# A change to a kernel

A Trainium2 kernel in raw Bass. Each change is traced through the code before it is run; then its result is given, and at the end why.

## The inputs

From the reference program:

~~~python
kernel_name = 'mk_decoder_preln_d2_seqx_r8_a91ad9'
~~~

The reference program's inputs, by name, type and shape:

~~~text
x: float32 [4, 256, 256]
itok_BxS_13_99985: int32 [4, 256]
ctx_2048: float32 [4, 256, 256]
L0_attn_Wq: float32 [256, 256]
L0_attn_bq: float32 [256]
L0_attn_Wk: float32 [64, 256]
L0_attn_bk: float32 [64]
L0_attn_Wv: float32 [64, 256]
L0_attn_bv: float32 [64]
L0_attn_Wo: float32 [256, 256]
L0_attn_bo: float32 [256]
L0_ffn_gate_w: float32 [8, 256]
L0_ffn_w1: float32 [8, 256, 352]
L0_ffn_w2: float32 [8, 176, 256]
L0_ffn_sw1: float32 [176, 256]
L0_ffn_sw2: float32 [176, 256]
L0_ffn_sw3: float32 [256, 176]
L1_attn_in_proj_w: float32 [2112, 256]
L1_attn_conv1d_weight: float32 [1536, 1, 4]
L1_attn_conv1d_bias: float32 [1536]
L1_attn_z_bias: float32 [512]
L1_attn_D: float32 [64]
L1_attn_out_proj_w: float32 [256, 512]
L1_ffn_gate_weight: float32 [8, 256]
L1_ffn_gate_up_weights: float32 [8, 352, 256]
L1_ffn_down_weights: float32 [8, 256, 176]
L1_ffn_shared_gate_up: float32 [704, 256]
L1_ffn_shared_down: float32 [256, 352]
~~~

## The kernel

This version passes the check below. Parts that the changes do not touch are left out, as marked.

~~~python
from contextlib import ExitStack
import numpy as np
import concourse.bass as bass
from concourse import mybir
ALU = mybir.AluOpType
ACT = mybir.ActivationFunctionType
AX = mybir.AxisListType
F32 = mybir.dt.float32
F32R = mybir.dt.float32r
BF16 = mybir.dt.bfloat16
I32 = mybir.dt.int32
U32 = mybir.dt.uint32
P = 128
B, L, D = 4, 256, 256
TOK = B * L
NT = L // P
KD = D // P
# ... lines 18 to 37 left out
DI, NS, NG, NV = 512, 64, 8, 64
PV = DI // NV
CONV = DI + 2 * NG * NS
CT = CONV // P
KS = 4
NB = 12
HG = 4
NHG = NV // HG
PAIRS = CT // 2
BESIDE_C = 8
FIRST_PAIRS = 9
FIRST_SPLITS = (8, 11)
# ... lines 50 to 59 stand in the diff
def schedule(stages):
    steps = []
    after = {s: stages[i + 1] if i + 1 < len(stages) else None for i, s in enumerate(stages)}
# ... lines 63 to 70 left out
        turn(stages[0], b)
    late, last_norm = [], []
    beside_c = BESIDE_C if "D" in stages and stages[stages.index("D") - 1:stages.index("D")] == "C" else 0
# ... lines 74 to 80 stand in the diff
        steps.append(("th", "D", divmod(m, PAIRS)))
        steps.append(("silu", "D", divmod(m, PAIRS)))
    for s in stages:
        steps.append(("switch", s, 0))
        nxt = after[s]
# ... lines 86 to 152 left out
        elif s in "CF":
            for hf in range(2):
# ... lines 155 to 182 left out
                for b in (2 * hf, 2 * hf + 1):
                    norm(s, b)
                    late.append((nxt, b))
        elif s == "D":
            if not beside_c:
                steps.append(("d_init", s, 0))
            while late:
                turn(*late.pop(0))
            steps.append(("dt_in", s, 0))
            chain = ["dt", "acum", "at", "ddt"]
            for m in range(beside_c, FIRST_PAIRS):
                din(m)
# ... lines 195 to 239 stand in the diff
                        norm(s, b - 1)
                    if b > 1:
                        turn(nxt, b - 2)
            turn(nxt, B - 2)
# ... lines 244 to 250 stand in the diff
        if kind in ("lt", "m_t", "gate", "cw_t", "dt_in", "at", "dy_t"):
            fill("T", kind, s, i)
        if kind == "dz":
            fill("V", kind, s, i)
        if kind == "acum":
# ... lines 256 to 278 left out
        if kind == "moe" and i[1] < SHARED[s] + ROUTED:
            fill("G", kind, s, *i)
            if i[1] >= SHARED[s]:
                fill("W", kind, s, *i)
        if kind == "b_y":
            fill("Y", s, i)
        if kind == "moe_y":
# ... lines 286 to 301 stand in the diff
            fill("T", kind, s, i)
        if kind == "state" and i % 2 == 1:
            for par in range(2):
                fill("V", kind, s, i, par)
        if kind == "dy":
            fill("V", kind, s, i)
    return at
def decoder(nc, A, out, stages="ABCDEF"):
    steps = schedule(stages)
    at = number(steps)
    with ExitStack() as ctx:
# ... lines 313 to 315 left out
            return ctx.enter_context(nc.psum_tensor(name, [P, 512], F32))
        def sem(name):
            return ctx.enter_context(nc.semaphore(name))
# ... lines 319 to 324 stand in the diff
        CW = bank[4]
        Y = bank[5:7]
        x = sb("x", [P, B * NT, D])
# ... lines 328 to 334 left out
        ident = sb("ident", [P, P])
# ... lines 336 to 361 left out
        win = sb("win", [P, KD, CONV + DI + NV])
        wout = sb("wout", [P, DI // P, D])
# ... lines 364 to 373 left out
        sb("before", [P, BEFORE])
# ... lines 375 to 411 left out
        xs = cut(2 * CT * L).rearrange("p (c i t) -> p c i t", c=2, i=CT)
        zt = cut(DI)
        zs = cut(2 * DI).rearrange("p (c n) -> p c n", c=2)
        NU = B * NT
        ddt = cut(NU * NV)
# ... lines 417 to 427 left out
        Xt = cut(2 * DI).rearrange("p (c n) -> p c n", c=2)
        Bt = cut(DI)
# ... lines 430 to 432 left out
        NM = 8
        M4 = cut(4 * 512).rearrange("p (c n) -> p c n", c=4)
        M = [M4[:, c, :] if c < 4 else early[:, (c - 4) * 512:(c - 3) * 512] for c in range(NM)]
        stt = cut(NG // 2 * NS).rearrange("p (g n) -> p g n", g=NG // 2)
        yo = cut(DI)
        yf = cut(DI)
        yfT = ys.rearrange("p (k q) -> p k q", k=DI // P)
        t_a, t_abs, t_u, t_1u = M[0:4]
        t_max, t_rest = yf, yo
        def sems(names):
            return [sem(n) for n in names.split()]
        x_in, const_in, attn_in, ctx_in, tok_in, gate_in, mix_in, hot_in = sems(
            "x_in const_in attn_in ctx_in tok_in gate_in mix_in hot_in")
        w_in = [sem(f"w_in{i}") for i in range(NW)]
        wh_ready, wl_ready, ah_ready, al_ready, x_split = sems("wh_ready wl_ready ah_ready al_ready x_split")
        w_used, stored, init = sems("w_used stored init")
# ... lines 449 to 454 stand in the diff
            "qk_ready v_copied parts_ready q_stacked stack_ready")
        mp_ready, m_landed, pv_used, attn_added = sems(
            "mp_ready m_landed pv_used attn_added")
        mask_ready, xm_dve, xm_pool, hm_dve, hm_pool, s_ready = sems("mask_ready xm_dve xm_pool hm_dve hm_pool s_ready")
        gsub_ready, gexp_ready, cwp_ready = sems("gsub_ready gexp_ready cwp_ready")
        raw_cleared, conv_done, tanh_ready, xs_ready = sems("raw_cleared conv_done tanh_ready xs_ready")
        z_tanh, halved = sems("z_tanh halved")
        zs_ready, nab_ready, u_ready, w_ready, ln_ready, dt_ready = sems(
            "zs_ready nab_ready u_ready w_ready ln_ready dt_ready")
        ap_ready, decin_ready, dec_ready = sems("ap_ready decin_ready dec_ready")
        rows_landed = [sem(f"rows_landed{i}") for i in range(2)]
        xsp_ready = sem("xsp_ready")
        du_ready, xd_ready, m_ready, m_used, yf_ready = sems("du_ready xd_ready m_ready m_used yf_ready")
# ... lines 468 to 470 left out
        beside_c = sum(k[0] == "din" for k in at["T"])
# ... lines 472 to 483 left out
        def xnT_of(s):
            return xnT[:, turned.index(s) % 2]
# ... lines 486 to 515 left out
        def _(sp):
            for b in range(B):
                sp.dma_start(x[:, NT * b:NT * b + NT, :], x_v[:, NT * b:NT * b + NT, :]).then_inc(x_in, 16)
            for dst, name in ((ident, "ident"), (identb, "identb"), (masks, "masks"), (maskt, "maskt")):
                sp.dma_start(dst[:, :], A[name]).then_inc(const_in, 16)
            for dst, name in ((wqkv, "wqkv"), (wo, "wo"), (rope, "rope")):
                sp.dma_start(dst[:, :, :], A[name]).then_inc(attn_in, 16)
            sp.dma_start(bqkv[:, :], row("bqkv", 384)).then_inc(attn_in, 16)
            sp.dma_start(bo[:, :], row("bo", D)).then_inc(attn_in, 16)
            sp.dma_start(tok32, row("tok", TOK)).then_inc(tok_in, 16)
            sp.dma_start(ctxT[:, :, :, :], A["ctxT"]).then_inc(ctx_in, 16)
            sp.dma_start(ctxn[:, :, :], ctx_v).then_inc(ctx_in, 16)
            sp.dma_start(gatew[:, :, :, :], A["gatew"]).then_inc(gate_in, 16)
            sp.dma_start(iota[:, :], A["iota"]).then_inc(gate_in, 16)
            sp.dma_start(sel[:, :, :], A["sel"]).then_inc(gate_in, 16)
            sp.dma_start(win[:, :, :], A["win"]).then_inc(mix_in, 16)
            sp.dma_start(wout[:, :, :], A["wout"]).then_inc(mix_in, 16)
            sp.dma_start(convw[:, :, :], A["convw"]).then_inc(mix_in, 16)
            sp.dma_start(zb[:, :], row("zb", DI)).then_inc(mix_in, 16)
            sp.dma_start(dskip[:, :], row("dskip", NV)).then_inc(mix_in, 16)
            sp.dma_start(tri[:, :, :], A["tri"]).then_inc(mix_in, 16)
            for kind, s, i in steps:
                if kind == "m_t":
                    k = attn_index(s, i)
                    sp.wait_ge(t_read, at["T"]["m_t", s, i] + 1)
                    if k >= 2:
                        sp.wait_ge(pv_used, 8 * (k - 1))
# ... lines 543 to 545 left out
                elif kind == "switch" and s == "D":
                    if first[s]:
                        sp.wait_ge(*previous(s))
                    sp.wait_ge(attn_in, 80)
                    sp.wait_ge(ctx_in, 32)
                    sp.dma_start(rows_s[3:RR, :, :, :], A["onehot"]).then_inc(hot_in, 16)
                    sp.dma_start(rows_z[0:3, :, :], A["ones3"]).then_inc(hot_in, 16)
                elif kind == "moe" and i[1] < SHARED[s] + ROUTED:
                    k = at["G"]["moe", s, i[0], i[1]] - g_other(s)
                    if k >= NW:
                        sp.wait_ge(wl_ready, k - NW + 1)
                    sp.dma_start(wmoe[:, k % NW, :], A["w" + s][i[1]]).then_inc(w_in[k % NW], 16)
                elif kind == "at":
# ... lines 559 to 565 stand in the diff
                                         ).then_inc(rows_landed[half], 16)
                        sp.dma_start(rows_z[3:3 + 3 * HG, gs_, :], nAT[:, half, :]).then_inc(rows_landed[half], 16)
            for landed, loads in ((x_in, 4), (tok_in, 1), (const_in, 4), (attn_in, 5), (ctx_in, 2), (gate_in, 3), (mix_in, 6)):
                sp.wait_ge(landed, 16 * loads)
            for b in range(B):
                sp.wait_ge(*added(stages[-1], b))
                sp.dma_start(out_v[:, NT * b:NT * b + NT, :], x[:, NT * b:NT * b + NT, :]).then_inc(stored, 16)
            sp.wait_ge(stored, 16 * B)
        @block.gpsimd
        def _(pool):
# ... lines 576 to 582 left out
            for kind, s, i in steps:
# ... lines 584 to 587 left out
                elif kind == "switch" and s in "AE":
                    if first[s]:
                        pool.wait_ge(*previous(s))
                    pool.wait_ge(rstd_ready, B * (first[s] + 1) - (s == "E" and "D" in first))
# ... lines 592 to 620 left out
                elif kind == "lt" and s in "CF":
                    pool.wait_ge(t_read, at["T"]["lt", s, i] + 1)
# ... lines 623 to 627 left out
                    g.tensor_tensor(xl[:, :, cols], xnT_of(s)[:, :, cols], xh[:, :, cols], ALU.subtract).then_inc(x_split, 1)
# ... lines 629 to 632 left out
                elif kind == "b_mask":
                    pool.wait_ge(mask_ready, E0 - 2)
                    pool.wait_ge(t_read, at["T"]["lt", s, 2 * i + 1] + 1)
# ... lines 636 to 645 left out
                elif kind == "d_init":
                    before_d(pool)
                    g.memset(raw[:, :, :, 0:KS - 1], 0.0).then_inc(raw_cleared, 1)
# ... lines 649 to 652 left out
                elif kind == "dt":
                    pool.wait_ge(t_read, at["T"]["dt_in", s, i] + 1)
# ... lines 655 to 658 left out
                    g.tensor_scalar(t_1u, t_u, 1.0, None, ALU.add).then_inc(w_ready, 1)
                    pool.wait_ge(w_ready, 1)
                    link(g.tensor_scalar(t_rest, t_1u, -1.0, None, ALU.add))
# ... lines 662 to 670 stand in the diff
                    if i >= 2:
                        pool.wait_ge(m_used, NHG * (i - 1))
                    x5 = Xt[:, c, :].rearrange("p (j g q w) -> p g j q w", j=HG, g=HG, w=PV)
# ... lines 674 to 676 left out
                    g.tensor_tensor(Du[:, c, :].rearrange("p (h w) -> p h w", w=PV),
                                    Xt[:, c, :].rearrange("p (h w) -> p h w", w=PV),
                                    ddt[:, i * NV:(i + 1) * NV].unsqueeze(2).to_broadcast([P, NV, PV]), ALU.mult).then_inc(du_ready, 1)
                    if c == 0:
                        pool.wait_ge(dec_ready, 1)
                        if i:
                            pool.wait_ge(t_full, at["T"]["state", s, i - 2] + 1)
# ... lines 684 to 687 left out
        def _(act):
# ... lines 689 to 697 left out
            for kind, s, i in steps:
                if kind == "switch":
                    start(s)
                elif kind == "lt":
                    act.wait_ge(t_full, at["T"]["lt", s, i] + 1)
                    a.copy(xnT_of(s)[:, :, i * L:(i + 1) * L], T[:, :].rearrange("p (k q) -> p k q", k=KD)
                           ).then_inc(t_read, 1)
                elif kind == "stack_t":
# ... lines 706 to 708 left out
                    for t in range(NT):
                        for j in (0, 2):
                            n = at["A"]["stack_t", s, i, t, j]
                            act.wait_ge(a_full, n + 1)
# ... lines 713 to 737 left out
                elif kind == "o_t" and s == "A":
                    act.wait_ge(t_full, at["T"]["o_t", s, i] + 1)
                    if i:
                        act.wait_ge(v_full, at["V"]["o", s, i - 1] + 1)
                    a.copy(yT[:, :, :], T[:, :].rearrange("p (k q) -> p k q", k=KD)).then_inc(t_read, 1)
# ... lines 743 to 749 left out
                elif kind == "gate":
                    act.wait_ge(t_full, at["T"]["gate", s, i] + 1)
# ... lines 752 to 754 left out
                    a.copy(lg[:, :, :], T[:, 0:TH * NE].rearrange("p (t e) -> p t e", t=TH)).then_inc(t_read, 1)
                    act.wait_ge(gsub_ready, h + 1)
                    a.activation(g2[:, :, :], g1[:, :, :], ACT.Exp).then_inc(gexp_ready, 1)
                elif kind == "cw_t":
                    act.wait_ge(t_full, at["T"]["cw_t", s, i] + 1)
# ... lines 760 to 762 left out
                    a.copy(cwT[:, :], T[:, :].bitcast(BF16)[0:3 * NE, 0:HALF]).then_inc(t_read, 1)
# ... lines 764 to 769 left out
                elif kind == "w_split":
# ... lines 771 to 774 left out
                    a.copy(wh[:, w % NS_, :], wmoe[:, w % NW, :]).then_inc(wh_ready, 1)
                elif kind == "a_split":
# ... lines 777 to 780 left out
                        act.wait_ge(g_read, n + 1)
                    else:
                        act.wait_ge(cw_read, at["W"]["moe", s, hf, j] + 1)
# ... lines 784 to 799 stand in the diff
                    if b >= 2:
                        act.wait_ge(v_read, at["V"]["state", s, NT * (b - 2) + 1, 1] + 1)
                    pair = bk[:, :].rearrange("p (i t) -> p i t", i=2)
                    for h in range(2):
                        ct = 2 * j + h
                        a.activation(xs[:, b % 2, ct, :], pair[:, h, :], ACT.Identity,
                                     bias=convw[:, ct, KS:KS + 1], scale=convw[:, ct, KS - 1:KS])
                    a.copy(raw[:, m % NRAW, :, KS - 1:], pair).then_inc(read, 1)
                elif kind == "th":
                    b, j = i
                    m = b * (CT // 2) + j
                    act.wait_ge(conv_done, (KS - 1) * (m + 1))
                    if m < beside_c:
                        half = xs[:, b % 2, 2 * j:2 * j + 2, :]
                        a.activation(half, half, ACT.Silu, scale=2.0).then_inc(xs_ready, 1)
                        continue
                    a.activation(raw[:, m % NRAW, :, KS - 1:], xs[:, b % 2, 2 * j:2 * j + 2, :], ACT.Tanh
                                 ).then_inc(tanh_ready, 1)
# ... lines 818 to 824 stand in the diff
                    a.activation(zs[:, i % 2, :], zt[:, :], ACT.Tanh).then_inc(z_tanh, 1)
                elif kind == "dt":
                    act.wait_ge(nab_ready, 1)
                    a.activation(t_u, t_abs, ACT.Exp, scale=-1.0).then_inc(u_ready, 1)
# ... lines 829 to 832 left out
                    a.activation(t_1u, t_abs, ACT.Exp, scale=-1.0).then_inc(ln_ready, 1)
                elif kind == "acum":
                    for k, t in ((0, t_a), (1, t_u)):
                        act.wait_ge(t_full, at["T"]["acum", s, k] + 1)
# ... lines 837 to 843 stand in the diff
                        act.wait_ge(rows_landed[1], 16 * 5 * i)
# ... lines 845 to 883 stand in the diff
                    a.copy(yfT[:, :, :], T[:, :].rearrange("p (k q) -> p k q", k=DI // P)).then_inc(t_read, 1)
        @block.tensor
        def _(pe):
            mm = nc.tensor.matmul
            tr = nc.tensor.transpose
            def t_bank(*key):
                if at["T"][key]:
                    pe.wait_ge(t_read, at["T"][key])
                return T
# ... lines 893 to 897 left out
            def a_bank(*key):
                n = at["A"][key]
                if n >= 3:
                    pe.wait_ge(a_read, n - 2)
                return AR[n % 3]
            def o_bank(*key):
                n = at["O"][key]
# ... lines 905 to 910 stand in the diff
                    bk = o_bank("ssd", s, u)
                    pe.wait_ge(xsp_ready, u + 1)
                pe.wait_ge(m_ready, k + 1)
                bk = O[at["O"]["ssd", s, u] % 2]
                quarter, h = divmod(hg, HG)
                for j in range(HG):
                    ins = mm(bk[j * 32:(j + 1) * 32, quarter * P:(quarter + 1) * P],
                             xsp[u % 2][:, quarter, h, j, :, :].rearrange("p q w -> p (q w)"),
                             M[k % NM][:, j * P:(j + 1) * P], start=(h == 0), stop=(h == HG - 1), skip_group_check=True)
                ins.then_inc(m_used, 1)
            pe.wait_ge(const_in, 64)
            for kind, s, i in steps:
                if kind == "switch":
# ... lines 924 to 930 stand in the diff
                                pe.wait_ge(read, done)
                    if s == "A":
                        pe.wait_ge(attn_in, 80)
# ... lines 934 to 939 left out
                elif kind == "lt":
# ... lines 941 to 947 left out
                    ins.then_inc(t_full, 1)
                elif kind == "qkv_mm" and s == "A":
                    i, t = i
                    pe.wait_ge(t_read, at["T"]["lt", s, i] + 1)
# ... lines 952 to 955 left out
                    ins.then_inc(v_full, 1)
                elif kind == "stack_t":
                    kk = attn_index(s, i)
                    for t in range(NT):
                        pe.wait_ge(q_stacked, NT * kk + t + 1)
                        pe.wait_ge(stack_ready, NT * kk + t + 1)
                        for j in range(3 if s == "A" else 4):
                            heads = 4 if j == 2 and s == "A" else 8
                            bank_of, full = ((a_bank, a_full), (v_bank, v_full))[j % 2]
# ... lines 965 to 968 left out
                            ins.then_inc(full, 1)
                elif kind == "s":
                    b, j = i
                    c = attn_index(s, b) % 2
                    pe.wait_ge(a_read, at["A"]["stack_t", s, b, NT - 1, 2] + 1)
# ... lines 974 to 1116 left out
                elif kind == "moe":
# ... lines 1118 to 1120 left out
                    if j < last:
# ... lines 1122 to 1131 left out
                        for half, full in ((0, g_full), (1, u_full)):
# ... lines 1133 to 1135 left out
                            ins.then_inc(full, 1)
                        if j >= SHARED[s]:
                            m = at["W"]["moe", s, hf, j]
                            if m:
                                pe.wait_ge(cw_read, m)
                            if j == SHARED[s]:
                                pe.wait_ge(t_read, at["T"]["cw_t", s, hf] + 1)
                            mm(CW[:, :], sel[:, j - SHARED[s], :], cwT[:, :], start=True, stop=True).then_inc(cw_full, 1)
                    if j >= DOWN_LAG:
# ... lines 1145 to 1148 left out
                        if j == 0:
                            m = at["Y"][s, 2 * hf]
                            if m:
                                pe.wait_ge(y_read, m)
                        for t in range(TH):
                            for p_, (a_, b_) in enumerate(((ah, wh), (al, wh), (ah, wl))):
                                ins = mm(Y[t // NT][:, (t % NT) * D:(t % NT + 1) * D], a_[:, w % NA, t * P:(t + 1) * P],
                                         b_[:, w % NS_, 2 * KD * P:], start=(j == 0 and t % NT == 0 and p_ == 0),
                                         stop=(j == last - 1 and p_ == 2), skip_group_check=True)
                        ins.then_inc(w_used, 1)
                elif kind == "din":
                    b, j = i
                    if PAIRS * b + j < beside_c:
# ... lines 1162 to 1181 stand in the diff
                    for u in range(NU):
                        for k in range(KD):
                            ins = mm(bk[:, u * NV:(u + 1) * NV], xnT_of(s)[:, k, u * P:(u + 1) * P],
                                     win[:, k, CONV + DI:], start=(k == 0), stop=(k == KD - 1))
                    ins.then_inc(t_full, 1)
                elif kind == "acum":
                    pe.wait_ge(dt_ready, 1)
                    for k in range(2):
                        bk = t_bank("acum", s, k)
                        mm(bk[:, :], tri[:, k, :], t_max, start=True, stop=True).then_inc(t_full, 1)
                elif kind == "at":
                    bk = t_bank("at", s, i)
                    pe.wait_ge(ap_ready, 1)
                    for h in range(2):
                        ins = tr(bk[:, :].bitcast(BF16)[0:RA, h * P:(h + 1) * P],
                                 ap_[:, i, h, :, :, :].rearrange("p j m g -> p (j m g)"), identb[:, :])
                    ins.then_inc(t_full, 1)
# ... lines 1199 to 1209 stand in the diff
                    for g2_ in range(NG // 2):
                        for par in range(2):
                            rows = slice(NS * par, NS * par + NS)
                            ins = mm(banks[par][:, g2_ * P:(g2_ + 1) * P], xs[rows, b % 2, 4 + g2_, c * P:(c + 1) * P],
                                     xs[rows, b % 2, 8 + g2_, c * P:(c + 1) * P], start=True, stop=True)
                            if g2_ == NG // 2 - 1:
                                ins.then_inc(v_full, 1)
                elif kind == "ssd":
                    u, hg = i
                    if hg % GH == 0:
# ... lines 1220 to 1240 stand in the diff
                                 XD[:, g_ * NS:(g_ + 1) * NS], start=True, stop=True)
                    ins.then_inc(t_full, 1)
                elif kind == "state":
                    b = i // NT
                    pe.wait_ge(t_read, at["T"]["state", s, i - 1] + 1)
                    banks = [v_bank("state", s, i, par) for par in range(2)]
                    for g2_ in range(NG // 2):
                        for par in range(2):
# ... lines 1249 to 1251 left out
                            if g2_ == NG // 2 - 1:
                                ins.then_inc(v_full, 1)
                elif kind == "dy_t":
                    bk = t_bank("dy_t", s, i)
                    pe.wait_ge(yf_ready, i + 1)
                    for k in range(DI // P):
                        ins = tr(bk[:, k * P:(k + 1) * P], yf[:, k * P:(k + 1) * P], ident[:, :])
                    ins.then_inc(t_full, 1)
# ... lines 1260 to 1267 stand in the diff
            v = nc.vector
            own = [0]
            def link(ins):
# ... lines 1271 to 1274 left out
            for kind, s, i in steps:
                if kind == "ln":
# ... lines 1277 to 1286 left out
                    if s != "E":
                        m = n - 2
                        if m >= 0 and stages[m // B] != "E":
                            dve.wait_ge(t_full, at["T"]["lt", stages[m // B], m % B] + 1)
# ... lines 1291 to 1294 left out
                elif kind == "qkv_split":
# ... lines 1296 to 1302 left out
                    if s == "A":
# ... lines 1304 to 1306 left out
                        dve.wait_ge(v_full, n + 1)
# ... lines 1308 to 1458 left out
                elif kind == "moe" and i[1] < SHARED[s] + ROUTED:
# ... lines 1460 to 1465 left out
                    if j >= SHARED[s]:
# ... lines 1467 to 1469 left out
                        v.tensor_tensor(act_[:, w % 2, :], act_[:, w % 2, :], CW[:, :], ALU.mult).then_inc(cw_read, 1)
# ... lines 1471 to 1481 left out
                elif kind == "tap":
                    b, j, k = i
                    m = b * (CT // 2) + j
                    if k == 1:
# ... lines 1486 to 1492 stand in the diff
                        ct = 2 * j + h
                        o = xs[:, b % 2, ct, :]
                        ins = v.scalar_tensor_tensor(o, raw[:, m % NRAW, h, KS - 1 - k:KS - 1 - k + L],
                                                     convw[:, ct, KS - 1 - k:KS - k], o, ALU.mult, ALU.add)
                    ins.then_inc(conv_done, 1)
                elif kind == "silu":
                    b, j = i
                    m = b * (CT // 2) + j
                    if m < beside_c:
                        continue
                    dve.wait_ge(tanh_ready, m - beside_c + 1)
# ... lines 1504 to 1514 stand in the diff
                elif kind == "dt":
                    dve.wait_ge(w_ready, 2)
                    dve.wait_ge(ln_ready, 2)
# ... lines 1518 to 1525 left out
                elif kind == "acum":
                    dve.wait_ge(t_read, at["T"]["acum", s, 1] + 1)
# ... lines 1528 to 1537 left out
                    for h in range(2):
                        ins = v.tensor_copy(ap_[:, :, h, :, 1, :], rest[:, :, h])
                    link(ins)
# ... lines 1541 to 1560 stand in the diff
                        dve.wait_ge(v_full, n + 1)
                        o4 = yo.rearrange("p (g j h w) -> p g j h w", g=NG // 2, j=2, w=PV)[:, :, par]
                        e4 = dec[:, i * NV:(i + 1) * NV].rearrange("p (g j h) -> p g j h", g=NG // 2, j=2)[:, :, par]
                        for g_ in range(NG // 2):
# ... lines 1565 to 1571 stand in the diff
                    dve.wait_ge(du_ready, i + 1)
                    dve.wait_ge(zs_ready, i + 1)
                    if i:
                        dve.wait_ge(t_full, at["T"]["dy_t", s, i - 1] + 1)
# ... lines 1576 to 1578 left out
                                    quarters(Du[:, c, :]), ALU.add).then_inc(v_read, 1)
                    dve.wait_ge(v_read, n + 1)
                    if c:
# ... lines 1582 to 1588 stand in the diff
def layouts(inp):
    bf = np.dtype("bfloat16")
    f = {k: np.asarray(v) for k, v in inp.items()}
# ... lines 1592 to 1654 left out
~~~

## The check

Each version is built for the chip and then run in the instruction-level simulator with its race detector on. The run must end, and the outputs must be finite and agree with the reference within bounds. A version can fail by a data race, a semaphore race, a deadlock, NaN or inf, wrong values, a read of memory that it has not written, or a refusal by the build. The simulator fills memory that was never written with NaN and refuses most reads of bytes that still belong to an earlier tile.

## Change 1, to the kernel above

~~~diff
--- before.py
+++ after.py
@@ -50,10 +50,16 @@
 LATER_SPLITS = (4, 8)
 REST = 1
 SECOND_SPLITS = (6, 10)
-LAST_UNIT = (5, "y_t"), (7, "dy_t"), (9, "dy")
-NEXT_UNIT = (6, "at"), (8, "dz"), (10, "zs"), (12, "xt"), (13, "cb")
-PAIR_AT = 1, 4, 9
 LAG = 5
+MUL_LAG = 2
+UNIT_SLOTS = ((0, "cb", 0), (3, "state", 0), (3, "at", 1), (6, "y_t", -1), (7, "dz", 1), (8, "dz2", 1), (9, "dy_t", -1),
+              (12, "dy", -1), (13, "dy2", -1), (14, "xt", 1), (15, "xt1", 1),
+              (4, "atc", 1), (5, "ysc", -1), (7, "stc", 0), (10, "yfc", -1), (11, "zth", 1), (15, "xtc", 1), (15, "xtp", 1),
+              (16, "xt1c", 1),
+              (1, "cbc", 0), (4, "yo", 0), (7, "yfs", -1), (9, "zt", 1), (12, "zsm", 1), (14, "dx", -1))
+PAIR_SLOTS = (((1, "din"), (2, "din2"), (3, "ev"), (5, 1), (6, 2), (8, 3), (9, "th"), (10, "silu")),
+              ((4, "din"), (5, "din2"), (6, "ev"), (9, 1), (10, 2), (11, 3), (12, "th"), (13, "silu")),
+              ((10, "din"), (11, "din2"), (12, "ev"), (13, 1), (14, 2), (15, 3), (16, "th"), (18, "silu")))
 RR = 3 + 3 * HG
 GH = NHG // 2
 RA = HG * 3 * GH
@@ -74,7 +80,7 @@
     if stages[0] == "B":
         steps.append(("tokens", "B", 0))
     def din(m):
-        steps.append(("din", "D", divmod(m, PAIRS)))
+        steps.extend((kind, "D", divmod(m, PAIRS)) for kind in ("din", "din2", "ev"))
     def taps(m):
         steps.extend(("tap", "D", (*divmod(m, PAIRS), k)) for k in range(1, KS))
     def silu(m):
@@ -195,45 +201,49 @@
                 if m > beside_c:
                     silu(m - 1)
                 if m == beside_c:
-                    steps.append(("dz", s, 0))
+                    steps.extend((kind, s, 0) for kind in ("dz", "dz2", "zt"))
                 taps(m)
                 if chain:
                     steps.append((chain.pop(0), s, 0))
+                    if steps[-1][0] == "at":
+                        steps.append(("atc", s, 0))
             silu(FIRST_PAIRS - 1)
-            if beside_c:
-                steps.append(("cb", s, 0))
             steps.extend((kind, s, 0) for kind in chain)
-            for kind in ("zs", "xt") + (() if beside_c else ("cb",)):
-                steps.append((kind, s, 0))
+            steps.extend((kind, s, 0) for kind in ("zth", "zsm", "xt", "xtc", "xtp", "xt1", "xt1c"))
             units = B * NT
+            slots = {}
+            def put(slot, kind, key):
+                slots.setdefault(slot, []).append((kind, s, key))
             for u in range(units + 1):
+                for p, kind, other in UNIT_SLOTS:
+                    v = u + other
+                    if not 0 <= v < units or (other == 1 and v == 0):
+                        continue
+                    if kind == "state" and v % 2 == 0:
+                        p += 3
+                    if (kind in ("stc", "xt1", "xt1c") and v % 2) or (kind == "yo" and v % 2 == 0):
+                        continue
+                    put(NHG * u + p, kind, v)
+                for n, marks in enumerate(PAIR_SLOTS):
+                    pair = divmod(FIRST_PAIRS + len(PAIR_SLOTS) * u + n, PAIRS)
+                    for p, kind in marks:
+                        if pair[0] < B:
+                            put(NHG * u + p, "tap" if kind in (1, 2, 3) else kind, (*pair, kind) if kind in (1, 2, 3) else pair)
+            for slot in range(NHG * (units + 1)):
+                u, p = divmod(slot, NHG)
+                if u < units:
+                    steps.append(("ssd", s, (u, p)))
+                if 0 <= slot - LAG < NHG * units:
+                    steps.append(("scan", s, divmod(slot - LAG, NHG)))
+                if 0 <= slot - MUL_LAG < NHG * units:
+                    steps.append(("mul", s, divmod(slot - MUL_LAG, NHG)))
+                steps.extend(slots.get(slot, []))
+                if u < units:
+                    steps.append(("exp", s, (u, p)))
+                if nxt == "E" and u == units - 1 and p in FIRST_SPLITS:
+                    steps.extend((kind, nxt, (0, FIRST_SPLITS.index(p))) for kind in ("qkv_split", "q_rest"))
                 b, c = divmod(u, NT)
-                beside = {}
-                if u:
-                    for hg, kind in LAST_UNIT:
-                        beside[hg] = [(kind, s, u - 1)]
-                if u < units:
-                    beside.setdefault(0, []).append(("state", s, u))
-                for n, hg in enumerate(PAIR_AT):
-                    pair = divmod(FIRST_PAIRS + len(PAIR_AT) * u + n, PAIRS)
-                    if pair[0] < B:
-                        beside.setdefault(hg, []).append(("din", s, pair))
-                        for k in range(1, KS):
-                            beside.setdefault(hg + k, []).append(("tap", s, (*pair, k)))
-                        beside.setdefault(hg + KS, []).append(("th", s, pair))
-                        beside.setdefault(hg + KS + 1, []).append(("silu", s, pair))
-                if u + 1 < units:
-                    for hg, kind in NEXT_UNIT:
-                        beside.setdefault(hg, []).append((kind, s, u + 1))
-                for hg in range(NHG if u < units else LAST_UNIT[-1][0] + 1):
-                    if u < units:
-                        steps.append(("ssd", s, (u, hg)))
-                    elif hg == 0:
-                        steps.append(("ssd_end", s, units))
-                    steps.extend(beside.get(hg, []))
-                    if nxt == "E" and u == units - 1 and hg in FIRST_SPLITS:
-                        steps.extend((kind, nxt, (0, FIRST_SPLITS.index(hg))) for kind in ("qkv_split", "q_rest"))
-                if c == 0 and b:
+                if p == NHG - 1 and c == 0 and b:
                     if b == B and nxt == "E":
                         last_norm.append(("ln", nxt, b - 1))
                     else:
@@ -244,7 +254,7 @@
             late.append((nxt, B - 1))
     return steps
 def number(steps):
-    at = {r: {} for r in "TVAOGWY"}
+    at = {r: {} for r in "TVAOGWYRS"}
     def fill(ring, *key):
         at[ring][key] = len(at[ring])
     for place, (kind, s, i) in enumerate(steps):
@@ -286,16 +296,16 @@
             for b in (2 * i, 2 * i + 1):
                 fill("Y", s, b)
         if kind == "din":
-            fill("A" if ("switch", s, 0) in steps[:place] else "T", kind, s, *i)
+            fill("R" if ("switch", s, 0) in steps[:place] else "T", kind, s, *i)
         if kind == "xt":
-            fill("A", kind, s, i, 0)
-            if i % 2 == 0:
-                fill("A", kind, s, i, 1)
+            fill("R", kind, s, i)
+        if kind == "xt1":
+            fill("T", kind, s, i)
         if kind == "cb":
             for par in range(2):
                 fill("V", kind, s, i, par)
         if kind == "ssd":
-            fill("A", kind, s, *i)
+            fill("S", kind, s, *i)
             if i[1] == 0:
                 fill("O", kind, s, i[0])
         if kind == "state" and i % 2 == 0:
@@ -319,6 +329,8 @@
         bank = [ps(f"bank{i}") for i in range(8)]
         V = bank[0:2]
         AR = [bank[2], bank[3], bank[6]]
+        S = bank[2:4]
+        R = bank[6]
         O = bank[4:6]
         T = bank[7]
         G = bank[0:4]
@@ -449,6 +461,7 @@
         dv, ac, pl = sems("dv ac pl")
         t_full, t_read, v_full, v_read, a_full, a_read, o_read = sems(
             "t_full t_read v_full v_read a_full a_read o_read")
+        e_full, e_read, r_full, r_read = sems("e_full e_read r_full r_read")
         g_full, u_full, g_read, cw_full, cw_read, y_full, y_read = sems("g_full u_full g_read cw_full cw_read y_full y_read")
         ve_ready, rstd_ready, xn_ready = sems("ve_ready rstd_ready xn_ready")
         qk_ready, v_copied, parts_ready, q_stacked, stack_ready = sems(
@@ -559,7 +572,7 @@
                     sp.wait_ge(t_read, at["T"]["at", s, i] + 1)
                     for half in range(2):
                         if i:
-                            sp.wait_ge(a_full, at["A"]["ssd", s, i - 1, GH * (half + 1) - 1] + 1)
+                            sp.wait_ge(e_full, at["S"]["ssd", s, i - 1, GH * (half + 1) - 1] + 1)
                         gs_ = slice(GH * half, GH * half + GH)
                         for j in range(HG):
                             sp.dma_start(rows_s[0:3, j, gs_, :], AT[3 * GH * j:3 * GH * (j + 1), half, :]
@@ -662,9 +675,9 @@
                     g.tensor_tensor(t_u, t_u, t_rest, ALU.subtract).then_inc(w_ready, 1)
                     g.memset(xsp[0], 0.0)
                     link(g.memset(xsp[1], 0.0))
-                elif kind == "xt":
+                elif kind == "xtp":
                     c = i % 2
-                    pool.wait_ge(a_read, at["A"]["xt", s, i, 0] + 1)
+                    pool.wait_ge(r_read, at["R"]["xt", s, i] + 1)
                     pool.wait_ge(dt_ready, 2)
                     if i >= 2:
                         pool.wait_ge(yf_ready, i - 1)
@@ -784,16 +797,15 @@
                     if w >= NA:
                         act.wait_ge(w_used, w - NA + 1)
                     a.copy(ah[:, w % NA, :], act_[:, w % 2, :]).then_inc(ah_ready, 1)
-                elif kind == "din":
+                elif kind == "ev":
                     b, j = i
                     m = b * (CT // 2) + j
                     if m < beside_c:
                         act.wait_ge(t_full, at["T"]["din", s, b, j] + 1)
                         bk, read = T, t_read
                     else:
-                        n = at["A"]["din", s, b, j]
-                        act.wait_ge(a_full, n + 1)
-                        bk, read = AR[n % 3], a_read
+                        act.wait_ge(r_full, at["R"]["din", s, b, j] + 1)
+                        bk, read = R, r_read
                     if m >= NRAW:
                         act.wait_ge(xs_ready, m - NRAW + 1)
                     act.wait_ge(halved, 1)
@@ -818,7 +830,7 @@
                 elif kind == "dt_in":
                     act.wait_ge(t_full, at["T"]["dt_in", s, i] + 1)
                     a.copy(t_a, T[:, :]).then_inc(t_read, 1)
-                elif kind == "zs":
+                elif kind == "zth":
                     act.wait_ge(v_read, at["V"]["dz", s, i] + 1)
                     if i >= 2:
                         act.wait_ge(yf_ready, i - 1)
@@ -837,7 +849,7 @@
                         a.copy(t, T[:, :]).then_inc(t_read, 1)
                     act.wait_ge(decin_ready, 1)
                     a.activation(dec, dec, ACT.Exp).then_inc(dec_ready, 1)
-                elif kind == "at":
+                elif kind == "atc":
                     act.wait_ge(t_full, at["T"]["at", s, i] + 1)
                     if i:
                         act.wait_ge(rows_landed[0], 16 * 5 * i)
@@ -845,39 +857,36 @@
                     src = T[:, :].bitcast(BF16)[0:RA, 0:2 * P].rearrange("p (i s) -> p i s", i=2)
                     a.copy(AT[:, :, :], src)
                     a.activation(nAT[:, :, :], src, ACT.Copy, scale=-1.0).then_inc(t_read, 1)
-                elif kind == "xt":
-                    n = at["A"]["xt", s, i, 0]
-                    act.wait_ge(a_full, n + 1)
+                elif kind == "xtc":
+                    act.wait_ge(r_full, at["R"]["xt", s, i] + 1)
                     if i >= 2:
                         act.wait_ge(xsp_ready, i - 1)
                         act.wait_ge(du_ready, i - 1)
                         act.wait_ge(xd_ready, (i - 2) // 2 + 1)
-                    a.copy(Xt[:, i % 2, :], AR[n % 3][:, :]).then_inc(a_read, 1)
-                    if i % 2 == 0:
-                        n = at["A"]["xt", s, i, 1]
-                        act.wait_ge(a_full, n + 1)
-                        if i:
-                            act.wait_ge(t_full, at["T"]["state", s, i - 2] + 1)
-                        a.copy(Bt, AR[n % 3][:, :]).then_inc(a_read, 1)
-                elif kind == "ssd":
+                    a.copy(Xt[:, i % 2, :], R[:, :]).then_inc(r_read, 1)
+                elif kind == "xt1c":
+                    act.wait_ge(t_full, at["T"]["xt1", s, i] + 1)
+                    if i:
+                        act.wait_ge(t_full, at["T"]["state", s, i - 2] + 1)
+                    a.copy(Bt, T[:, :]).then_inc(t_read, 1)
+                elif kind == "exp":
                     u, hg = i
-                    n = at["A"]["ssd", s, u, hg]
                     k = NHG * u + hg
-                    act.wait_ge(a_full, n + 1)
+                    act.wait_ge(e_full, k + 1)
                     if k >= NM:
                         act.wait_ge(m_used, k - NM + 1)
-                    a.activation(M[k % NM], AR[n % 3][:, :], ACT.Exp).then_inc(a_read, 1)
-                elif kind == "state" and i % 2 == 0:
+                    a.activation(M[k % NM], S[k % 2][:, :], ACT.Exp).then_inc(e_read, 1)
+                elif kind == "stc":
                     act.wait_ge(t_full, at["T"]["state", s, i] + 1)
                     if i:
                         act.wait_ge(v_full, at["V"]["state", s, i - 1, 1] + 1)
                     a.copy(stt[:, :, :], T[:, 0:NG // 2 * NS].rearrange("p (g n) -> p g n", g=NG // 2)).then_inc(t_read, 1)
-                elif kind == "y_t" and s == "D":
+                elif kind == "ysc":
                     act.wait_ge(m_used, NHG * (i + 1))
                     if i:
                         act.wait_ge(v_full, at["V"]["dy", s, i - 1] + 1)
                     a.copy(ys, O[at["O"]["ssd", s, i] % 2][:, :]).then_inc(o_read, 1)
-                elif kind == "dy_t":
+                elif kind == "yfc":
                     act.wait_ge(t_full, at["T"]["dy_t", s, i] + 1)
                     if i:
                         act.wait_ge(v_full, at["V"]["dy", s, i - 1] + 1)
@@ -905,6 +914,15 @@
                 if n >= 2:
                     pe.wait_ge(o_read, n - 1)
                 return O[n % 2]
+            def s_bank(*key):
+                n = at["S"][key]
+                if n >= 2:
+                    pe.wait_ge(e_read, n - 1)
+                return S[n % 2]
+            def r_bank(*key):
+                if at["R"][key]:
+                    pe.wait_ge(r_read, at["R"][key])
+                return R
             def scan(s, u, hg):
                 k = NHG * u + hg
                 if hg == 0:
@@ -924,7 +942,7 @@
                     if first[s] and s != "C":
                         pe.wait_ge(*previous(s))
                         for ring, read in (("V", v_read), ("A", a_read), ("O", o_read), ("G", g_read),
-                                           ("W", cw_read), ("Y", y_read)):
+                                           ("W", cw_read), ("Y", y_read), ("S", e_read), ("R", r_read)):
                             done = sum(1 for key in at[ring] if stage_of(ring, key) in first
                                        and first[stage_of(ring, key)] < first[s])
                             if done:
@@ -1162,20 +1180,26 @@
                         pe.wait_ge(mix_in, 96)
                         bk, full = t_bank("din", s, b, j), t_full
                     else:
-                        bk, full = a_bank("din", s, b, j), a_full
+                        bk, full = r_bank("din", s, b, j), r_full
                     pe.wait_ge(t_read, at["T"]["lt", s, b] + 1)
-                    for h in range(2):
-                        ct = 2 * j + h
-                        for k in range(KD):
-                            ins = mm(bk[:, h * L:(h + 1) * L], win[:, k, ct * P:(ct + 1) * P],
-                                     xnT_of(s)[:, k, b * L:(b + 1) * L], start=(k == 0), stop=(k == KD - 1))
+                    for k in range(KD):
+                        mm(bk[:, 0:L], win[:, k, 2 * j * P:(2 * j + 1) * P],
+                           xnT_of(s)[:, k, b * L:(b + 1) * L], start=(k == 0), stop=(k == KD - 1))
+                elif kind == "din2":
+                    b, j = i
+                    bk, full = (T, t_full) if PAIRS * b + j < beside_c else (R, r_full)
+                    ct = 2 * j + 1
+                    for k in range(KD):
+                        ins = mm(bk[:, L:2 * L], win[:, k, ct * P:(ct + 1) * P],
+                                 xnT_of(s)[:, k, b * L:(b + 1) * L], start=(k == 0), stop=(k == KD - 1))
                     ins.then_inc(full, 1)
                 elif kind == "dz":
                     bk = v_bank("dz", s, i)
-                    for k in range(KD):
-                        ins = mm(bk[:, :], xnT_of(s)[:, k, i * P:(i + 1) * P], win[:, k, CONV:CONV + DI],
-                                 start=(k == 0), stop=(k == KD - 1))
-                    ins.then_inc(v_full, 1)
+                    mm(bk[:, :], xnT_of(s)[:, 0, i * P:(i + 1) * P], win[:, 0, CONV:CONV + DI],
+                       start=True, stop=False, skip_group_check=True)
+                elif kind == "dz2":
+                    mm(V[at["V"]["dz", s, i] % 2][:, :], xnT_of(s)[:, 1, i * P:(i + 1) * P], win[:, 1, CONV:CONV + DI],
+                       start=False, stop=True, skip_group_check=True).then_inc(v_full, 1)
                 elif kind == "dt_in":
                     bk = t_bank("dt_in", s, i)
                     pe.wait_ge(t_read, at["T"]["lt", s, B - 1] + 1)
@@ -1199,11 +1223,15 @@
                 elif kind == "xt":
                     b, c = divmod(i, NT)
                     pe.wait_ge(xs_ready, (CT // 2) * (b + 1))
-                    for part in range(2 if c == 0 else 1):
-                        bk = a_bank("xt", s, i, part)
-                        for k in range(4):
-                            ins = tr(bk[:, k * P:(k + 1) * P], xs[:, b % 2, 4 * part + k, c * P:(c + 1) * P], ident[:, :])
-                        ins.then_inc(a_full, 1)
+                    bk = r_bank("xt", s, i)
+                    for k in range(4):
+                        ins = tr(bk[:, k * P:(k + 1) * P], xs[:, b % 2, k, c * P:(c + 1) * P], ident[:, :])
+                    ins.then_inc(r_full, 1)
+                elif kind == "xt1":
+                    bk = t_bank("xt1", s, i)
+                    for k in range(4):
+                        ins = tr(bk[:, k * P:(k + 1) * P], xs[:, i // NT % 2, 4 + k, 0:P], ident[:, :])
+                    ins.then_inc(t_full, 1)
                 elif kind == "cb":
                     b, c = divmod(i, NT)
                     banks = [v_bank("cb", s, i, par) for par in range(2)]
@@ -1220,21 +1248,17 @@
                         if u == 0 and hg == 0:
                             pe.wait_ge(hot_in, 32)
                         pe.wait_ge(rows_landed[hg // GH], 16 * 5 * (u + 1))
-                    bk = a_bank("ssd", s, u, hg)
+                    bk = s_bank("ssd", s, u, hg)
                     mm(bk[:, :], identb[:, :], maskt[:, :].unsqueeze(1).to_broadcast([P, HG, P]),
                        start=True, stop=False, skip_group_check=True)
                     mm(bk[:, :], rows_z[:, hg, :], rows_s[:, :, hg, :], start=False, stop=True,
-                       skip_group_check=True).then_inc(a_full, 1)
-                    k = NHG * u + hg - LAG
-                    if k >= 0:
-                        scan(s, *divmod(k, NHG))
-                elif kind == "ssd_end":
-                    for k in range(NHG * i - LAG, NHG * i):
-                        scan(s, *divmod(k, NHG))
+                       skip_group_check=True).then_inc(e_full, 1)
+                elif kind == "scan":
+                    scan(s, *i)
                 elif kind == "state" and i % 2 == 0:
                     bk = t_bank("state", s, i)
                     pe.wait_ge(xd_ready, i // 2 + 1)
-                    pe.wait_ge(a_read, at["A"]["xt", s, i, 1] + 1)
+                    pe.wait_ge(t_read, at["T"]["xt1", s, i] + 1)
                     for g_ in range(NG):
                         lo = NS * (g_ % 2)
                         ins = mm(bk[lo:lo + NS, (g_ // 2) * NS:(g_ // 2 + 1) * NS], Bt[:, g_ * NS:(g_ + 1) * NS],
@@ -1260,8 +1284,12 @@
                 elif kind == "dy":
                     bk = v_bank("dy", s, i)
                     pe.wait_ge(t_read, at["T"]["dy_t", s, i] + 1)
-                    for k in range(DI // P):
-                        ins = mm(bk[:, 0:D], yfT[:, k, :], wout[:, k, :], start=(k == 0), stop=(k == DI // P - 1))
+                    for k in range(DI // P // 2):
+                        mm(bk[:, 0:D], yfT[:, k, :], wout[:, k, :], start=(k == 0), stop=False, skip_group_check=True)
+                elif kind == "dy2":
+                    for k in range(DI // P // 2, DI // P):
+                        ins = mm(V[at["V"]["dy", s, i] % 2][:, 0:D], yfT[:, k, :], wout[:, k, :],
+                                 start=False, stop=(k == DI // P - 1), skip_group_check=True)
                     ins.then_inc(v_full, 1)
         @block.vector
         def _(dve):
@@ -1486,7 +1514,7 @@
                         if m < beside_c:
                             dve.wait_ge(t_read, at["T"]["din", s, b, j] + 1)
                         else:
-                            dve.wait_ge(a_read, at["A"]["din", s, b, j] + 1)
+                            dve.wait_ge(r_read, at["R"]["din", s, b, j] + 1)
                     else:
                         dve.wait_ge(conv_done, (KS - 1) * m + k - 1)
                     for h in range(2):
@@ -1504,11 +1532,13 @@
                     half = xs[:, b % 2, 2 * j:2 * j + 2, :]
                     v.scalar_tensor_tensor(half, raw[:, m % NRAW, :, KS - 1:], 1.0, half, ALU.add, ALU.mult
                                            ).then_inc(xs_ready, 1)
-                elif kind == "dz":
+                elif kind == "zt":
                     n = at["V"]["dz", s, i]
+                    if i >= 1:
+                        dve.wait_ge(zs_ready, i)
                     dve.wait_ge(v_full, n + 1)
                     v.scalar_tensor_tensor(zt[:, :], V[n % 2][:, :], 0.5, zb[:, :], ALU.mult, ALU.add).then_inc(v_read, 1)
-                elif kind == "zs":
+                elif kind == "zsm":
                     dve.wait_ge(z_tanh, i + 1)
                     v.scalar_tensor_tensor(zs[:, i % 2, :], zs[:, i % 2, :], 1.0, zt[:, :], ALU.add, ALU.mult
                                            ).then_inc(zs_ready, 1)
@@ -1541,20 +1571,20 @@
                     for h in range(2):
                         ins = v.tensor_tensor(ap_[:, :, h, :, 2, :], rest[:, :, h], ap_[:, :, h, :, 1, :], ALU.subtract)
                     ins.then_inc(ap_ready, 1)
-                elif kind == "cb":
+                elif kind == "cbc":
                     for par in range(2):
                         n = at["V"]["cb", s, i, par]
                         dve.wait_ge(v_full, n + 1)
                         v.tensor_copy(CBs[:, i % 2, par:NG:2, :], V[n % 2][:, :].rearrange("p (g s) -> p g s", g=NG // 2)
                                       ).then_inc(v_read, 1)
-                elif kind == "ssd":
+                elif kind == "mul":
                     u, hg = i
                     if hg == 0:
                         dve.wait_ge(v_read, at["V"]["cb", s, u, 1] + 1)
-                    dve.wait_ge(a_read, at["A"]["ssd", s, u, hg] + 1)
+                    dve.wait_ge(e_read, NHG * u + hg + 1)
                     m = M[(NHG * u + hg) % NM].rearrange("p (h z) -> p h z", h=HG)
                     v.tensor_tensor(m, m, CBs[:, u % 2, hg // (NV // NG):NG:NG // HG, :], ALU.mult).then_inc(m_ready, 1)
-                elif kind == "state" and i % 2 == 1:
+                elif kind == "yo":
                     dve.wait_ge(dec_ready, 1)
                     for par in range(2):
                         n = at["V"]["state", s, i, par]
@@ -1565,7 +1595,7 @@
                             ins = v.tensor_tensor(o4[:, g_], V[n % 2][:, g_ * NS:(g_ + 1) * NS].rearrange("p (h w) -> p h w", w=PV),
                                                   e4[:, g_].unsqueeze(2).to_broadcast([P, NG, PV]), ALU.mult)
                         ins.then_inc(v_read, 1)
-                elif kind == "y_t":
+                elif kind == "yfs":
                     b, c = divmod(i, NT)
                     n = at["V"]["y_t", s, i]
                     dve.wait_ge(v_full, n + 1)
@@ -1582,7 +1612,7 @@
                         dve.wait_ge(v_read, at["V"]["state", s, i, 1] + 1)
                         link(v.tensor_tensor(yf, yf, yo, ALU.add))
                     v.tensor_tensor(yf, yf, zs[:, c, :], ALU.mult).then_inc(yf_ready, 1)
-                elif kind == "dy":
+                elif kind == "dx":
                     n = at["V"]["dy", s, i]
                     dve.wait_ge(v_full, n + 1)
                     v.tensor_tensor(x[:, i, :], x[:, i, :], V[n % 2][:, 0:D], ALU.add).then_inc(v_read, 1)
~~~

### Trace

1. The diff, hunk by hunk.
- Constants: `LAST_UNIT`, `NEXT_UNIT` and `PAIR_AT` go. `MUL_LAG`, `UNIT_SLOTS` and `PAIR_SLOTS` arrive.
- `din` in the schedule emits `din`, `din2`, `ev`.
- D prologue: `dz`, `dz2`, `zt`; an `atc` after a popped `at`; `zth`, `zsm`, `xt`, `xtc`, `xtp`, `xt1`, `xt1c`; the early `cb` goes.
- The unit loop becomes a slot table of 16 slots per unit (NHG = 64/4), with `scan`, `mul` and `exp` as steps.
- `number`: new rings R and S; `xt1` moves to T.
- Banks: S = 2,3 and R = 6. New semaphores `e_full`, `e_read`, `r_full`, `r_read`.
- SP `at`: waits on `e_full`. Pool `xt` becomes `xtp`.
- ACT: `din`→`ev`, `zs`→`zth`, `at`→`atc`, `xt`→`xtc`/`xt1c`, `ssd`→`exp`, `state`→`stc`, `y_t`→`ysc`, `dy_t`→`yfc`.
- PE: `s_bank`, `r_bank`, `din2`, `dz2`, `xt1`, `scan`, `dy2`; the switch also drains S and R.
- DVE: `zt`, `zsm`, `cbc`, `mul`, `yo`, `yfs`, `dx`.

2. S ring. `s_bank` waits `e_read` ≥ n-1 for n ≥ 2. Each slot emits `ssd`, `scan`, `mul`, slot entries, then `exp`. At slot 2, `ssd` needs one `exp`, which was listed at slot 0. At slot 127 it needs 126, listed by slot 125. `mul` of slot k-2 waits `e_read` k-1, and `exp` k-2 is earlier. `scan` k-5 waits `m_ready` k-4, and that `mul` stands at slot k-3. `exp` k waits `m_used` k-7, from the scan of k-8 at slot k-3. All of these point backwards in the list.

3. R ring, one bank. In a unit: `din` 1, `din2` 2, `ev` 3; then 4, 5, 6; then 10, 11, 12; then `xt` 14, `xtc` 15. Each writer follows the previous reader, and `pe.wait_ge(r_read, at["R"][key])` enforces that. `xt`(2) at unit 1 slot 14 needs 12 pairs; pair 11 gets its `silu` at slot 18 of unit 0, which is unit 1 slot 2. Pairs end at 9 + 3·5 = 24 with u = 4. Tap order is 5,6,8 / 9,10,11 / 13,14,15, so the `conv_done` counts stay in sequence.

4. Can `ev` of pair 12 hang? It sits at unit 1 slot 3 and waits for `v_read` of `state`(1), par 1, which `yo` gives at slot 4. DVE before that needs only `mul` k = 16+2 at slot 4, whose `exp` is at slot 2. PE issues `state`(1) at slot 3 and needs only `stc`(0) and `cbc`. The forward wait therefore resolves: `yo` depends on nothing behind that `ev`.

5. V ring: `cb` 0, `state` 3, `y_t` 6, `dz` 7, `dy` 12; readers at 1, 4, 7, 9, 14, the same order on DVE. `dz`/`dz2` split one accumulation group over two slots, with nothing else written to that bank between. The Trainium skill states that a `first_mm` in the same bank and quadrants clears the bits, and nothing else is written there between, so `dz2` adds properly. `dy`/`dy2` is alike. The `zt` buffer is guarded by `dve.wait_ge(zs_ready, i)`.

6. T ring in the loop: `at` 3/`atc` 4, even `state` 6/`stc` 7, `dy_t` 9/`yfc` 10, `xt1` 15/`xt1c` 16. PE and ACT visit them in one order. For units from 1 up each writer has its reader. Unit 0 must come from the prologue, since `other == 1 and v == 0` skips it, though no u gives v = 0 there anyway (u = -1 does not occur).

7. Does the prologue emit `("atc", "D", 0)`? The only place is
`steps.append((chain.pop(0), s, 0))` / `if steps[-1][0] == "at":` / `steps.append(("atc", s, 0))`, inside `for m in range(beside_c, FIRST_PAIRS)`. With `stages="ABCDEF"`, the slice before "D" is "C", so `beside_c` = `BESIDE_C` = 8. `FIRST_PAIRS` = 9. The loop runs for m = 8 alone. `chain` is `["dt", "acum", "at", "ddt"]`; that trip pops "dt", and the test for "at" is false.

8. What is left is `["acum", "at", "ddt"]`, emitted by the unchanged line `steps.extend((kind, s, 0) for kind in chain)`. It adds `at` with no `atc`. Were `beside_c` 0, nine trips would pop everything and `atc` would appear; the default stages do not take that path. The lines left out are unchanged and predate the name `atc`, so they cannot supply it.

9. Consequence. The ACT branch that reads T for this step is now `elif kind == "atc"`; the old `elif kind == "at"` is gone from ACT. PE still performs `at`(0) through `t_bank("at", s, i)` and increments `t_full`. Let N be `at["T"]["at","D",0]`. Reads before it bring `t_read` to N. The (N+1)th increment, the one on `nAT` in `atc`, has no step.

10. Who waits for it? SP: `sp.wait_ge(t_read, at["T"]["at", s, i] + 1)`, that is N+1. PE: the next T user is `xt1`(0), numbered N+1; `t_bank` does `pe.wait_ge(t_read, N+1)`. The next ACT increment of `t_read` would be `xt1c`(0), which waits `t_full` ≥ N+2, given only by `xt1`(0). PE waits for ACT and ACT waits for PE, while SP never starts the `rows_landed` transfers. Could `xt`/`xtc` help? They signal `r_full` and `r_read`, not `t_read`, so the ring stays at N.

11. Does anything fail before this? `din2` for m < 8 picks T by `PAIRS * b + j < beside_c`, matching `din` (PAIRS = 6, pairs 0..7 in C), with `ev` adjacent. PE's `ddt`-side work is not printed as using T. No earlier race was found. The omitted `stage_of` decides the S and R drain at switch E, but that is after the stall.

12. Forecast: the slot table is sound in the waits checked, yet the prologue drops `atc` for unit 0 when eight pairs run beside C. `t_read` would stop one short, and PE, ACT and SP would wait for ever. This holds on every schedule, so a deadlock is expected first.

Verdict before the run: it deadlocks (chance of passing: 4 in 100).

### Result

The version deadlocked.

~~~text
DeadlockException: Deadlock detected!
simulate(): machine quiescent with 19 timeline(s) still parked — deadlock:
  Core 0: ACT waits for PE, PE waits for ACT.
  Core 0: ACT is stuck at I-1334 (TensorCopy, kernel.py:871): t_full (Sem122) is 40 and must be >=
~~~

## Trying a fix

Steps 7 to 10 found it. Line 871 is `a.copy(Bt, T[:, :])` in `xt1c`(0). `t_full` is 40, after `at`(0); the cut threshold is 41 by step 10. PE's `xt1`(0) waits for the missing `atc`(0). The leftover-chain line must supply it directly after `at`.

~~~diff
--- before.py
+++ after.py
@@ -209,5 +209,6 @@
                         steps.append(("atc", s, 0))
             silu(FIRST_PAIRS - 1)
-            steps.extend((kind, s, 0) for kind in chain)
+            for kind in chain:
+                steps.extend((k, s, 0) for k in ((kind, "atc") if kind == "at" else (kind,)))
             steps.extend((kind, s, 0) for kind in ("zth", "zsm", "xt", "xtc", "xtp", "xt1", "xt1c"))
             units = B * NT
~~~

`atc`(0) now follows `at`(0), so `t_read` reaches N+1, which releases `xt1`(0) and lets SP start the first `rows_landed` transfers. No ring number moves, because `atc` fills none, and the nine-trip path cannot emit it twice. The unit loop runs for the first time: its printed waits for rings S, R, V and T check out, but a hidden race, or the left-out `stage_of` at switch E, could still fail it. A pass is likely. Chance of passing: 82 in 100.

The patched version passed the check.

The run confirms that `atc`(0) was what was missing, and the unit loop now also runs to the end with outputs within bounds; the patched version was not run on a chip. The patch cures the fault: it adds only the missing reader step and takes back no part of the change. The slot table already pairs each later `at` with an `atc`, so no other place needs mending.

## Why change 1 failed

The deciding rule comes from the code: each write of T needs its ACT reader step, because `t_bank` lets PE reuse the single bank only after that reader's `t_read` increment. Before the change one `at` step drove PE, ACT and SP alike, so emitting the producer emitted the reader too. A chip would hang too: the Trainium skill on hangs lists unsatisfiable semaphore waits as a cause.

The trace in hindsight. The forecast was right, and steps 7 to 10 decided it. The result settles step 12's claim that the stall comes first in the simulated run. Step 4's forward wait and step 5's split accumulation also stand in the patched version, which cleared the check. Step 8 inferred, rather than saw, that left-out lines add no `atc`; the repair agrees. Step 11 left the `stage_of` drain open, and the patched version passed with it as it is.

To carry over. When one schedule step is split into a producer and a separately named reader, list every place that emits the producer, leftover `extend` calls included, and run the list with the default constants to see that the reader follows each one.
